# Normalised decay scan, eight-head attention and a table-lookup feed-forward stage

A Trainium2 kernel in raw Bass, and a series of changes to it. Each change is traced through the code, then its result is given.

The kernel takes two batches of 128 channels by 256 positions through a normalised scan with learned decays, eight-head attention, and a feed-forward stage that VectorE computes in `table()`. TensorE does the transposes and matmuls into one PSUM tensor `ps` of eight banks, whose regions are reused under many names. ScalarE does the `Exp` and `Ln` work and many copies out of PSUM, VectorE does statistics, maxima, subtractions and normalisation, and Pool builds constants and padded buffers. Attention runs over 16 batch-head pairs in four groups of four: `scores_by_query` feeds `largest`, `shift_rows` and the copies in `even_shifts` and `odd_shifts` put the negated maxima into `qT`, and `scores_by_key`, `sums` and `values` follow. Each engine runs its own unrolled stream, and named semaphores with explicit counts are all that orders the streams.

## The inputs

The reference program's inputs, by name, type and shape:

~~~text
x: float32 [2, 128, 16, 16]
L0_conv_log_A: float32 [16]
L0_conv_dt_w: float32 [16]
L0_conv_dt_b: float32 []
L0_conv_ln_w: float32 [16, 16]
L0_conv_ln_b: float32 [16, 16]
L1_attn_w_qkv: float32 [384, 128]
L1_attn_w_out: float32 [128, 128]
L1_attn_b_out: float32 [128]
~~~

## The kernel

This version passes the check below.

~~~python
import math
from contextlib import ExitStack
import concourse.bass as bass
from concourse import mybir
F32 = mybir.dt.float32
F16 = mybir.dt.float16
BF16 = mybir.dt.bfloat16
U32 = mybir.dt.uint32
ALU = mybir.AluOpType
ACT = mybir.ActivationFunctionType
AX_X = mybir.AxisListType.X
P = 128
B, C, HW = 2, 128, 256
D = 16
HALVES = HW // P
NT = B * HALVES
ROWS = P // D
GROUP = C // 32
HEADS, HD = 8, 16
PAIRS = HEADS // 2
HG = 4
NG = B * HEADS // HG
VW = 32
EPS = 1e-5
DECAY = -math.log(0.9)
LO, SA, OUT_LO, SHL, SHR = 16, 24, 32, 39, 40
WIN = 4
HOT_N = SHR + 1 - LO
LN_EXP_SET = 6
WARM_Z, WARM_SCAN = 3, 9
SHIFTS_BEFORE_SUMS, SUMS_BEFORE_SHIFTS = (2, 3, 4, 4), (0, 0, 1, 2)
SHIFT_UNIT = 256.0
def conv_attn_ffn(nc, x, log_A, dt_w, dt_b, ln_w, ln_b, w_qkv, w_out, b_out, out):
    with ExitStack() as ctx:
        def sb(name, shape, dt=F32):
            return ctx.enter_context(nc.sbuf_tensor(name, shape, dt))
        def sem(name):
            return ctx.enter_context(nc.semaphore(name))
        x_sb = sb("x_sb", [P, B, HW])
        wqkv_sb = sb("wqkv_sb", [P, 3, P])
        wout_sb = sb("wout_sb", [P, P])
        wout_pad = sb("wout_pad", [P, 2, HG, VW])
        params = sb("params", [5, P])
        loga_bc = sb("loga_bc", [P, D])
        dtb_bc = sb("dtb_bc", [P, 1])
        bout_bc = sb("bout_bc", [P, P])
        wT = sb("wT", [P, 3, P])
        woutT = sb("woutT", [P, 2, P])
        pcol = sb("pcol", [P, 5])
        dtw_blocks = sb("dtw_blocks", [P, ROWS])
        exp_loga = sb("exp_loga", [P, D])
        ident = sb("ident", [P, P])
        ident16 = sb("ident16", [P, P], F16)
        group_avg = sb("group_avg", [P, P])
        row_mask = sb("row_mask", [P, ROWS])
        qmk = sb("qmk", [P, HW], F16)
        ones_v = sb("ones_v", [P, VW])
        win_w = sb("win_w", [P, D])
        iota_i = sb("iota_i", [P, D])
        cst = sb("cst", [P, B, 6])
        cmv = sb("cmv", [P, B, 3])
        gmv = sb("gmv", [P, B, 3])
        negvar = sb("negvar", [P, B])
        rs_in = sb("rs_in", [P, 2, B])
        rs_ln = sb("rs_ln", [P, 2, B])
        rs = sb("rs", [P, 2, B])
        one_s = sb("one_s", [P, B])
        neg_ms = sb("neg_ms", [P, B])
        xh = sb("xh", [P, B, HW])
        y0 = sb("y0", [P, B, HW])
        xn = sb("xn", [P, NT, C])
        sp_abs = sb("sp_abs", [P, NT * ROWS])
        sp_exp = sb("sp_exp", [P, NT * ROWS])
        sp_ln = sb("sp_ln", [P, NT * ROWS])
        sp_relu = sb("sp_relu", [P, NT * ROWS])
        sp_sum = sb("sp_sum", [P, NT * ROWS])
        sp_a = sb("sp_a", [P, NT * ROWS])
        decay = sb("decay", [P, B, D, D])
        hs = sb("hs", [P, NT, C])
        t1 = sb("t1", [P, NT, C])
        t1b = sb("t1b", [P, NT, C])
        tst = sb("tst", [P, NT, 6])
        tmv = sb("tmv", [P, NT, 2])
        tln = sb("tln", [P, NT])
        trs = sb("trs", [P, NT])
        xt = sb("xt", [P, NT, C])
        xtT = sb("xtT", [P, NT * P])
        q_parts = sb("q_parts", [P, NT, HEADS, 2, 2, HD], F16)
        k_parts = sb("k_parts", [P, NT, HEADS, 2, 2, HD], F16)
        qT = sb("qT", [P, HEADS, NT * P], F16)
        kT = sb("kT", [P, HEADS, NT * P], F16)
        v_aug = sb("v_aug", [P, NT, HEADS, VW])
        negmax = sb("negmax", [P, NG, HG, HALVES])
        mparts = sb("mparts", [P, NG, HALVES, HG, VW], F16)
        probs = sb("probs", [P, B * HEADS, HALVES, HW])
        rsum = sb("rsum", [P, NG, HW])
        oT = sb("oT", [P, NG, HW])
        t2 = sb("t2", [P, NT, C])
        fst = sb("fst", [P, NT, 6])
        fmv = sb("fmv", [P, NT, 2])
        fln = sb("fln", [P, NT])
        frs = sb("frs", [P, NT])
        xf = sb("xf", [P, NT, C])
        t3 = sb("t3", [P, NT, C])
        cold = sb("cold", [P, NT, HOT_N])
        mark = sb("mark", [P, NT])
        is_shl = sb("is_shl", [P, NT])
        sgn = sb("sgn", [P, NT])
        either = sb("either", [P, NT])
        off = sb("off", [P, NT])
        cand = sb("cand", [P, NT, 3, D])
        first = sb("first", [P, NT, 3])
        idx = sb("idx", [P, NT, 3], U32)
        val = sb("val", [P, NT], U32)
        amt0 = sb("amt0", [P, NT])
        amt = sb("amt", [P, NT], U32)
        shifted = sb("shifted", [P, NT], U32)
        nib = sb("nib", [P, NT, 2], U32)
        nib_on = sb("nib_on", [P, NT, 2])
        eq = sb("eq", [P, NT, 2, D])
        warm = sb("warm", [P, 512], BF16)
        y_sb = sb("y_sb", [P, B, HW])
        ps = ctx.enter_context(nc.psum_tensor("ps", [P, 8, 512], F32))
        xhT_ps, y0T_ps, aT_ps = ps[:, 0:2, 0:HW], ps[:, 2:4, 0:HW], ps[:, 4:6, 0:HW]
        w_ps = ps[:, 6, :]
        g_ps = ps[:, 7, 0:6].rearrange("p (b k) -> p b k", k=3)
        pcol_ps = ps[:, 5, 0:5]
        z_ps = ps[:, 7, 32:32 + NT * ROWS]
        xtT_ps = ps[:, 0:2, 0:HW]
        qkv_ps = ps[:, 2:6, :]
        qT_ps = [ps[:, 0, :].bitcast(F16), ps[:, 6, :].bitcast(F16)]
        kT_ps = [ps[:, 1, :].bitcast(F16), ps[:, 7, :].bitcast(F16)]
        s1_ps = [ps[:, 0, :], ps[:, 1, :]]
        s2_ps = [ps[:, 2:4, :], ps[:, 4:6, :]]
        woutT_ps = ps[:, 6, 0:2 * P]
        mT_ps = ps[:, 7, 0:HW // 2].bitcast(F16)
        pv_ps, sum_ps = ps[:, 6, 0:HW], ps[:, 7, HW:2 * HW]
        proj_ps, y_ps = ps[:, 0:2, 0:HW], ps[:, 4:6, 0:HW]
        s_x = [sem(f"x{b}_in") for b in range(B)]
        s_wqkv, s_wout, s_params, s_bc = sem("wqkv_in"), sem("wout_in"), sem("params_in"), sem("bc_in")
        s_ident, s_gavg, s_consts, s_pad = sem("ident"), sem("gavg"), sem("consts"), sem("pads")
        s_pool = sem("pool_step")
        s_dve = sem("dve_step")
        s_act = sem("act_step")
        s_gst, s_gps, s_rsin, s_rs = sem("gstats"), sem("gavg_done"), sem("rs_in"), sem("rs_ready")
        s_y0c, s_xh, s_y0 = sem("y0_coefs"), sem("xh_ready"), sem("y0_ready")
        s_xhT, s_y0T, s_pcolT, s_wTp = sem("xhT_done"), sem("y0T_done"), sem("pcolT_done"), sem("wT_done")
        s_pcol, s_dtw, s_wT, s_ela = sem("pcol_ready"), sem("dtw_ready"), sem("wT_ready"), sem("expA_ready")
        s_xnv, s_xna, s_z = sem("xn_dve"), sem("xn_act"), sem("z_done")
        s_warm = sem("warm_ready")
        s_scan, s_tst = sem("scan_done"), sem("tstats_ready")
        s_abs = sem("abs_ready")
        s_spl, s_spa, s_dec, s_aT = sem("softplus_ln"), sem("softplus_a"), sem("decay_ready"), sem("aT_done")
        s_t1, s_tmv, s_trs, s_xt = sem("t1_ready"), sem("tvar_ready"), sem("trs_ready"), sem("xt_ready")
        s_xtTp, s_xtT, s_qkv = sem("xtT_done"), sem("xtT_ready"), sem("qkv_done")
        s_hi, s_v, s_lo = sem("hi_ready"), sem("v_ready"), sem("lo_ready")
        s_qTp, s_kTp, s_even, s_odd = sem("qT_done"), sem("kT_done"), sem("even_stacks"), sem("odd_stacks")
        s_s1, s_max, s_mp, s_mT = sem("s1_done"), sem("max_ready"), sem("mparts_ready"), sem("mT_done")
        s_mre, s_mro = sem("even_shifts"), sem("odd_shifts")
        s_s2, s_exp, s_pv, s_oT = sem("s2_done"), sem("exp_done"), sem("pv_done"), sem("oT_ready")
        s_sum, s_rsum = sem("sums_done"), sem("rsum_ready")
        s_wpad, s_wo, s_woT = sem("wout_padded"), sem("woutT_done"), sem("woutT_ready")
        s_proj, s_t2 = sem("proj_done"), sem("t2_ready")
        s_t1b, s_fmv, s_frs, s_t3 = sem("t1b_ready"), sem("fvar_ready"), sem("frs_ready"), sem("t3_ready")
        s_yT, s_y0s, s_y1, s_out = sem("yT_done"), sem("y0s_ready"), sem("y1s_ready"), sem("out_done")
        block = ctx.enter_context(nc.Block())
        def twice(v):
            return v.rearrange("p (h d) -> p h d", d=HD).unsqueeze(2).broadcast_to([P, HEADS, 2, HD])
        def tiles(b):
            return range(HALVES * b, HALVES * (b + 1))
        @block.sync
        def _(sp):
            xv = x.rearrange("b c h w -> c b (h w)")
            for b in range(B):
                sp.dma_start(x_sb[:, b, :], xv[:, b, :]).then_inc(s_x[b], 16)
            sp.dma_start(wqkv_sb[:], w_qkv.rearrange("(k p) h -> p k h", p=P)).then_inc(s_wqkv, 16)
            sp.dma_start(wout_sb[:], w_out).then_inc(s_wout, 16)
            yv = out.rearrange("b c h w -> c b (h w)")
            for b in range(B):
                sp.wait_ge((s_y0s, s_y1)[b], 1)
                sp.dma_start(yv[:, b, :], y_sb[:, b, :]).then_inc(s_out, 16)
            sp.wait_ge(s_out, 16 * B)
        @block.gpsimd
        def _(pool):
            given = {}
            def link(ins, s=s_pool):
                given[s] = given.get(s, 0) + 1
                ins.then_inc(s, 1)
                pool.wait_ge(s, given[s])
            link(pool.memset(ident[:], 0.0))
            link(pool.memset(group_avg[:], 1.0 / GROUP))
            link(pool.memset(row_mask[:], 1.0))
            link(pool.affine_select(out=ident[:], in_=ident[:], compare_op=ALU.not_equal, fill=1.0, base=0,
                               pattern=[[-1, P]], channel_multiplier=1), s_ident)
            gv = group_avg[:].rearrange("p (g i) -> p g i", i=GROUP)
            link(pool.affine_select(out=gv, in_=gv, compare_op=ALU.is_ge, fill=0.0, base=0,
                                    pattern=[[-GROUP, P // GROUP], [0, GROUP]], channel_multiplier=1))
            link(pool.affine_select(out=gv, in_=gv, compare_op=ALU.is_ge, fill=0.0, base=GROUP - 1,
                               pattern=[[GROUP, P // GROUP], [0, GROUP]], channel_multiplier=-1), s_gavg)
            link(pool.affine_select(out=row_mask[:], in_=row_mask[:], compare_op=ALU.is_ge, fill=0.0, base=0,
                                    pattern=[[-D, ROWS]], channel_multiplier=1))
            link(pool.affine_select(out=row_mask[:], in_=row_mask[:], compare_op=ALU.is_ge, fill=0.0, base=D - 1,
                               pattern=[[D, ROWS]], channel_multiplier=-1), s_gavg)
            pool.wait_ge(s_ident, 1)
            link(pool.tensor_copy(ident16[:], ident[:]), s_consts)
            qv, kv = (m[:].rearrange("p (g a e) t -> p g a e t", a=2, e=2) for m in (qT, kT))
            for e in range(2):
                free = slice(P // 2 * (1 - e), P // 2 * (2 - e))
                link(pool.memset(kT[:].rearrange("p (a e) t -> p a e t", e=2)[free, :, e, :], 0.0))
                for a in range(2):
                    row = P // 2 * (1 - e) + VW * a
                    link(pool.memset(kv[row:row + 2, :, a, e, :], SHIFT_UNIT), s_pad)
                link(pool.memset(qT[:].rearrange("p (a e) t -> p a e t", e=2)[free, :, e, :], 0.0), s_pad)
            link(pool.memset(v_aug[:], 0.0), s_pad)
            link(pool.memset(mparts[:], 0.0), s_pad)
            link(pool.iota(qmk[:], pattern=[[1, HW]], base=0, channel_multiplier=-1,
                           allow_small_or_imprecise_dtypes=True))
            link(pool.tensor_scalar(qmk[:], qmk[:], 0.0, 0.0, ALU.max, ALU.add), s_consts)
            link(pool.memset(wout_pad[:], 0.0))
            pool.wait_ge(s_wout, 16)
            pool.tensor_copy(wout_pad[:].rearrange("p g j w -> p (g j) w")[:, :, 0:HD],
                             wout_sb[:].rearrange("p (h d) -> p h d", d=HD)).then_inc(s_wpad, 1)
            link(pool.memset(ones_v[:], 1.0), s_consts)
            link(pool.iota(iota_i[:], pattern=[[1, D]], base=0, channel_multiplier=0,
                      allow_small_or_imprecise_dtypes=True), s_consts)
            link(pool.iota(win_w[:], pattern=[[1, D]], base=1 << 23, channel_multiplier=0,
                      allow_small_or_imprecise_dtypes=True), s_consts)
            pool.wait_ge(s_bc, 48)
            for b in range(B):
                pool.wait_ge(s_t1, b + 1)
                for t in tiles(b):
                    pool.tensor_tensor(t1b[:, t, :], t1[:, t, :], bout_bc[:], ALU.add).then_inc(s_t1b, 1)
        @block.scalar
        def _(act):
            act.add_instruction(mybir.InstLoadActFuncSet(name=nc.get_next_instruction_name(),
                                                         act_func_set_id=LN_EXP_SET, ins=[], outs=[]))
            lw = ln_w.rearrange("(t a) d -> t (a d)", t=HALVES)
            lb = ln_b.rearrange("(t a) d -> t (a d)", t=HALVES)
            act.dma_start(params[0:2, :], lw).then_inc(s_params, 16)
            act.dma_start(params[2:4, :], lb).then_inc(s_params, 16)
            act.dma_start(params[4:5, :].rearrange("p (r d) -> p r d", d=D),
                          dt_w.rearrange("(a r d) -> a r d", a=1, r=1).broadcast_to([1, ROWS, D])).then_inc(s_params, 16)
            act.dma_start(loga_bc[:], log_A.rearrange("(a d) -> a d", a=1).broadcast_to([P, D])).then_inc(s_bc, 16)
            act.dma_start(dtb_bc[:], dt_b.broadcast_to([P, 1])).then_inc(s_bc, 16)
            act.dma_start(bout_bc[:], b_out.rearrange("(a d) -> a d", a=1).broadcast_to([P, P])).then_inc(s_bc, 16)
            steps = [0]
            def link(ins):
                steps[0] += 1
                ins.then_inc(s_act, 1)
                act.wait_ge(s_act, steps[0])
            act.wait_ge(s_rsin, 1)
            link(act.activation(rs_ln[:], rs_in[:], ACT.Ln))
            act.activation(rs[:], rs_ln[:], ACT.Exp, scale=-0.5).then_inc(s_rs, 1)
            act.wait_ge(s_y0c, 2)
            def y0_part(b):
                act.activation(y0[:, b, :], x_sb[:, b, :], ACT.Identity, bias=neg_ms[:, b:b + 1],
                               scale=one_s[:, b:b + 1]).then_inc(s_y0, 1)
            y0_part(0)
            act.wait_ge(s_pcol, 1)
            act.wait_ge(s_xhT, 2)
            for h in range(HALVES):
                act.activation(xn[:, HALVES + h, :], xhT_ps[:, 1, P * h:P * (h + 1)], ACT.Identity,
                               bias=pcol[:, 2 + h:3 + h], scale=pcol[:, h:h + 1]).then_inc(s_xna, 1)
            y0_part(1)
            act.wait_ge(s_bc, 48)
            act.activation(exp_loga[:], loga_bc[:], ACT.Exp).then_inc(s_ela, 1)
            act.wait_ge(s_z, 1)
            act.activation(sp_abs[:], z_ps, ACT.Abs, bias=dtb_bc[:]).then_inc(s_abs, 1)
            act.wait_ge(s_abs, 1)
            link(act.activation(sp_exp[:], sp_abs[:], ACT.Exp, scale=-1.0))
            act.activation(sp_ln[:], sp_exp[:], ACT.Ln, bias=1.0).then_inc(s_spl, 1)
            for b in range(B):
                act.wait_ge(s_spa, b + 1)
                act.activation(decay[:, b, :, :], sp_a[:, D * b:D * (b + 1)].unsqueeze(2).broadcast_to([P, D, D]),
                               ACT.Exp, scale=-1.0).then_inc(s_dec, 1)
            act.wait_ge(s_wTp, 1)
            act.mul(wT[:, 0, :], w_ps[:, 0:P], 1.0 / (math.sqrt(HD) * DECAY)).then_inc(s_wT, 1)
            act.copy(wT[:, 1:3, :], w_ps[:, P:3 * P].rearrange("p (k h) -> p k h", k=2)).then_inc(s_wT, 1)
            for b in range(B):
                act.wait_ge(s_tmv, 2 * b + 2)
                link(act.activation(tln[:, 2 * b:2 * b + 2], tmv[:, 2 * b:2 * b + 2, 1], ACT.Ln, bias=EPS))
                act.activation(trs[:, 2 * b:2 * b + 2], tln[:, 2 * b:2 * b + 2], ACT.Exp, scale=-0.5)\
                   .then_inc(s_trs, 1)
            def high_parts(t):
                act.wait_ge(s_qkv, t + 1)
                act.copy(q_parts[:, t, :, 0, :, :], twice(qkv_ps[:, t, 0:P])).then_inc(s_hi, 1)
                act.copy(k_parts[:, t, :, :, 0, :], twice(qkv_ps[:, t, P:2 * P])).then_inc(s_hi, 1)
            def v_part(t):
                act.wait_ge(s_lo, 2 * t + 2)
                if t == 0:
                    act.wait_ge(s_pad, 7)
                act.copy(v_aug[:, t, :, 0:HD],
                         qkv_ps[:, t, 2 * P:3 * P].rearrange("p (h d) -> p h d", d=HD)).then_inc(s_v, 1)
            def even_stacks(b):
                for src, dst, s_done in ((qT_ps, qT, s_qTp), (kT_ps, kT, s_kTp)):
                    act.wait_ge(s_done, b + 1)
                    act.copy(dst[:].rearrange("p (a e) t -> p a e t", e=2)[0:P // 2, :, 0, HW * b:HW * (b + 1)],
                             src[b][0:P // 2, :].rearrange("p (a t) -> p a t", a=PAIRS)).then_inc(s_even, 1)
            def even_shifts(g):
                act.wait_ge(s_mT, g + 1)
                act.copy(qT[:].rearrange("p (a e) t -> p a e t", e=2)[P // 2:P, 2 * (g % 2):2 * (g % 2) + 2, 0,
                                                                      HW * (g // 2):HW * (g // 2 + 1)],
                         mT_ps[P // 2:P, :].unsqueeze(1).broadcast_to([P // 2, 2, HW])).then_inc(s_mre, 1)
            for t in range(NT - 1):
                high_parts(t)
            v_part(0)
            v_part(1)
            even_stacks(0)
            high_parts(NT - 1)
            v_part(2)
            v_part(3)
            act.wait_ge(s_wo, 1)
            act.copy(woutT[:].rearrange("p g c -> p (g c)"), woutT_ps).then_inc(s_woT, 1)
            even_stacks(1)
            def token_scale(b):
                act.wait_ge(s_fmv, 2 * b + 2)
                link(act.activation(fln[:, 2 * b:2 * b + 2], fmv[:, 2 * b:2 * b + 2, 1], ACT.Ln, bias=EPS))
                act.activation(frs[:, 2 * b:2 * b + 2], fln[:, 2 * b:2 * b + 2], ACT.Exp, scale=-0.5)\
                   .then_inc(s_frs, 1)
            for c in range(B * HEADS // 2):
                if c % 2 == 0:
                    even_shifts(c // 2)
                act.wait_ge(s_s2, c + 1)
                act.activation(probs[:, 2 * c:2 * c + 2, :, :].rearrange("p h k q -> p (h k q)"),
                               s2_ps[c % 2].rearrange("p a n -> p (a n)"), ACT.Exp, scale=DECAY)\
                   .then_inc(s_exp, 1)
            token_scale(0)
            token_scale(1)
            act.wait_ge(s_yT, B)
            act.copy(y_sb[:, 1, :], y_ps[:, 1, :]).then_inc(s_y1, 1)
        @block.vector
        def _(dve):
            steps = [0]
            def link(*many):
                for ins in many:
                    steps[0] += 1
                    ins.then_inc(s_dve, 1)
                dve.wait_ge(s_dve, steps[0])
            dve.memset(warm[:], 0.0).then_inc(s_warm, 1)
            for b in range(B):
                dve.wait_ge(s_x[b], 16)
                link(dve.bn_stats(cst[:, b, :], x_sb[:, b, :]))
            link(*[dve.bn_aggr(cmv[:, b, 0:2], cst[:, b, :]) for b in range(B)])
            for b in range(B):
                dve.scalar_tensor_tensor(cmv[:, b, 2:3], cmv[:, b, 0:1], cmv[:, b, 0:1], cmv[:, b, 1:2],
                                         ALU.mult, ALU.add).then_inc(s_gst, 1)
            dve.wait_ge(s_gps, 1)
            link(dve.tensor_copy(gmv[:], g_ps))
            link(*[dve.scalar_tensor_tensor(negvar[:, b:b + 1], gmv[:, b, 0:1], gmv[:, b, 0:1], gmv[:, b, 2:3],
                                            ALU.mult, ALU.subtract) for b in range(B)])
            link(dve.tensor_scalar(rs_in[:, 0, :], negvar[:], -1.0, EPS, ALU.mult, ALU.add))
            dve.scalar_tensor_tensor(rs_in[:, 1, :], rs_in[:, 0, :], EPS, cmv[:, :, 1], ALU.mult, ALU.add)\
               .then_inc(s_rsin, 1)
            dve.wait_ge(s_pcolT, 1)
            dve.tensor_copy(pcol[:], pcol_ps).then_inc(s_pcol, 1)
            dve.wait_ge(s_pcol, 1)
            dve.wait_ge(s_gavg, 2)
            dve.tensor_scalar(dtw_blocks[:], row_mask[:], pcol[:, 4:5], None, ALU.mult).then_inc(s_dtw, 1)
            dve.wait_ge(s_rs, 1)
            for b in range(B):
                dve.tensor_scalar(xh[:, b, :], x_sb[:, b, :], cmv[:, b, 0:1], rs[:, 1, b:b + 1],
                                  ALU.subtract, ALU.mult).then_inc(s_xh, 1)
                if b == 0:
                    dve.tensor_scalar(one_s[:], rs[:, 0, :], 1.0, None, ALU.add).then_inc(s_y0c, 1)
                    dve.scalar_tensor_tensor(neg_ms[:], gmv[:, :, 0], -1.0, rs[:, 0, :], ALU.mult, ALU.mult)\
                       .then_inc(s_y0c, 1)
            dve.wait_ge(s_xhT, 1)
            for h in range(HALVES):
                dve.tensor_scalar(xn[:, h, :], xhT_ps[:, 0, P * h:P * (h + 1)], pcol[:, h:h + 1], pcol[:, 2 + h:3 + h],
                                  ALU.mult, ALU.add).then_inc(s_xnv, 1)
            dve.wait_ge(s_abs, 1)
            dve.wait_ge(s_bc, 48)
            link(dve.tensor_scalar(sp_relu[:], z_ps, dtb_bc[:], 0.0, ALU.add, ALU.max))
            dve.wait_ge(s_spl, 1)
            link(dve.tensor_tensor(sp_sum[:], sp_relu[:], sp_ln[:], ALU.add))
            dve.wait_ge(s_ela, 1)
            for b in range(B):
                dve.tensor_tensor(sp_a[:, D * b:D * (b + 1)], sp_sum[:, D * b:D * (b + 1)], exp_loga[:], ALU.mult)\
                   .then_inc(s_spa, 1)
            for b in range(B):
                dve.wait_ge(s_aT, b + 1)
                if b == 0:
                    dve.wait_ge(s_xnv, 2)
                else:
                    dve.wait_ge(s_xna, 2)
                for t in tiles(b):
                    dve.tensor_tensor_scan(hs[:, t, :], aT_ps[:, b, P * (t % 2):P * (t % 2 + 1)], xn[:, t, :], 0.0,
                                           ALU.mult, ALU.add).then_inc(s_scan, 1)
            for b in range(B):
                dve.wait_ge(s_y0T, b + 1)
                dve.wait_ge(s_scan, 2 * b + 2)
                dve.tensor_tensor(t1[:, 2 * b:2 * b + 2, :], y0T_ps[:, b, :].rearrange("p (t c) -> p t c", c=C),
                                  hs[:, 2 * b:2 * b + 2, :], ALU.add).then_inc(s_t1, 1)
            for t in range(NT):
                dve.wait_ge(s_t1, t // 2 + 1)
                dve.bn_stats(tst[:, t, :], t1[:, t, :]).then_inc(s_tst, 1)
                if t % 2 == 1:
                    for u in (t - 1, t):
                        dve.wait_ge(s_tst, u + 1)
                        dve.bn_aggr(tmv[:, u, :], tst[:, u, :]).then_inc(s_tmv, 1)
            for t in range(NT):
                dve.wait_ge(s_trs, t // 2 + 1)
                dve.wait_ge(s_tmv, t + 1)
                dve.tensor_scalar(xt[:, t, :], t1[:, t, :], tmv[:, t, 0:1], trs[:, t:t + 1],
                                  ALU.subtract, ALU.mult).then_inc(s_xt, 1)
            for b in range(B):
                dve.wait_ge(s_xtTp, b + 1)
                dve.tensor_copy(xtT[:, HW * b:HW * (b + 1)], xtT_ps[:, b, :]).then_inc(s_xtT, 1)
            def low_parts(t):
                dve.wait_ge(s_hi, 2 * t + 2)
                dve.tensor_tensor(q_parts[:, t, :, 1, :, :], twice(qkv_ps[:, t, 0:P]), q_parts[:, t, :, 0, :, :],
                                  ALU.subtract).then_inc(s_lo, 1)
                dve.tensor_tensor(k_parts[:, t, :, :, 1, :], twice(qkv_ps[:, t, P:2 * P]), k_parts[:, t, :, :, 0, :],
                                  ALU.subtract).then_inc(s_lo, 1)
            def odd_stacks(b):
                for src, dst, s_done in ((qT_ps, qT, s_qTp), (kT_ps, kT, s_kTp)):
                    dve.wait_ge(s_done, b + 1)
                    dve.tensor_copy(dst[:].rearrange("p (a e) t -> p a e t", e=2)[P // 2:P, :, 1, HW * b:HW * (b + 1)],
                                    src[b][P // 2:P, :].rearrange("p (a t) -> p a t", a=PAIRS)).then_inc(s_odd, 1)
            def odd_shifts(g):
                dve.wait_ge(s_mT, g + 1)
                dve.tensor_copy(qT[:].rearrange("p (a e) t -> p a e t", e=2)[0:P // 2, 2 * (g % 2):2 * (g % 2) + 2, 1,
                                                                             HW * (g // 2):HW * (g // 2 + 1)],
                                mT_ps[0:P // 2, :].unsqueeze(1).broadcast_to([P // 2, 2, HW])).then_inc(s_mro, 1)
            def invert(g):
                dve.wait_ge(s_sum, g + 1)
                dve.reciprocal(rsum[:, g, :], sum_ps).then_inc(s_rsum, 1)
            def normalise(g):
                dve.wait_ge(s_rsum, g + 1)
                dve.wait_ge(s_pv, g + 1)
                dve.tensor_tensor(oT[:, g, :], pv_ps, rsum[:, g, :], ALU.mult).then_inc(s_oT, 1)
            def residual(b):
                dve.wait_ge(s_proj, b + 1)
                dve.wait_ge(s_t1b, 2 * b + 2)
                dve.tensor_tensor(t2[:, 2 * b:2 * b + 2, :], proj_ps[:, b, :].rearrange("p (t c) -> p t c", c=C),
                                  t1b[:, 2 * b:2 * b + 2, :], ALU.add).then_inc(s_t2, 1)
                dve.wait_ge(s_t2, b + 1)
                link(*[dve.bn_stats(fst[:, t, :], t2[:, t, :]) for t in tiles(b)])
                for t in tiles(b):
                    dve.bn_aggr(fmv[:, t, :], fst[:, t, :]).then_inc(s_fmv, 1)
            def token_norm(b):
                dve.wait_ge(s_frs, b + 1)
                dve.wait_ge(s_fmv, 2 * b + 2)
                link(*[dve.tensor_scalar(xf[:, t, :], t2[:, t, :], fmv[:, t, 0:1], frs[:, t:t + 1],
                                         ALU.subtract, ALU.mult) for t in tiles(b)])
            def table():
                link(dve.tensor_scalar(cold[:], xf[:, :, LO:LO + HOT_N], 0.5, 16.0, ALU.is_le, ALU.mult),
                     dve.tensor_scalar(mark[:], xf[:, :, 0], 0.5, None, ALU.is_gt),
                     dve.tensor_scalar(is_shl[:], xf[:, :, SHL], 0.5, None, ALU.is_gt),
                     dve.tensor_scalar(either[:], xf[:, :, SHR], 0.5, None, ALU.is_gt))
                for k in range(3):
                    dve.tensor_tensor(cand[:, :, k, :], cold[:, :, WIN * k:WIN * k + D],
                                      win_w[:].unsqueeze(1).broadcast_to([P, NT, D]), ALU.add).then_inc(s_dve, 1)
                steps[0] += 3
                link(dve.tensor_tensor(either[:], is_shl[:], either[:], ALU.max))
                link(dve.tensor_reduce(first[:], cand[:], AX_X, ALU.min),
                     dve.tensor_tensor(either[:], either[:], mark[:], ALU.mult),
                     dve.tensor_scalar(sgn[:], is_shl[:], 2.0, -1.0, ALU.mult, ALU.add))
                link(dve.tensor_scalar(idx[:], first[:].bitcast(U32), 15, None, ALU.bitwise_and))
                link(dve.tensor_tensor(amt0[:], idx[:, :, 2], sgn[:], ALU.mult),
                     dve.scalar_tensor_tensor(val[:], idx[:, :, 1], 16.0, idx[:, :, 0], ALU.mult, ALU.add))
                link(dve.tensor_scalar(amt[:], amt0[:], 16.0, None, ALU.add),
                     dve.tensor_scalar(off[:], either[:], -32.0, 32.0, ALU.mult, ALU.add))
                link(dve.tensor_tensor(shifted[:], val[:], amt[:], ALU.logical_shift_left),
                     dve.tensor_tensor(t3[:], t2[:], xf[:], ALU.add))
                link(*[dve.tensor_scalar(nib[:, :, k], shifted[:], 16 + 4 * k, 15, ALU.logical_shift_right,
                                         ALU.bitwise_and) for k in range(2)])
                link(dve.tensor_tensor(nib_on[:], nib[:], off[:].unsqueeze(2).broadcast_to([P, NT, 2]), ALU.add))
                link(dve.tensor_tensor(eq[:], iota_i[:].unsqueeze(1).unsqueeze(1).broadcast_to([P, NT, 2, D]),
                                       nib_on[:].unsqueeze(3).broadcast_to([P, NT, 2, D]), ALU.is_equal))
                for k in range(2):
                    window = t3[:, :, OUT_LO + WIN * k:OUT_LO + WIN * k + D]
                    ins = dve.scalar_tensor_tensor(window, eq[:, :, k, :], 2.0, window, ALU.mult, ALU.add)
                    if k == 0:
                        link(ins)
                    else:
                        ins.then_inc(s_t3, 1)
            def largest(h):
                g = h // HG
                dve.wait_ge(s_s1, h + 1)
                dve.tensor_reduce(negmax[:, g, h % HG, :], s1_ps[h % 2].rearrange("p (q k) -> p q k", q=HALVES),
                                  AX_X, ALU.max, negate=True).then_inc(s_max, 1)
                if h % HG == HG - 1:
                    dve.wait_ge(s_max, h + 1)
                    if g == 0:
                        dve.wait_ge(s_pad, 8)
                    nm = negmax[:, g, :, :].rearrange("p (a e) t -> p t e a", e=2)
                    parts = [mparts[:, g, :, :, i].rearrange("p t (e a) -> p t e a", e=2) for i in range(2)]
                    link(*[dve.tensor_scalar(parts[0][:, :, 1 - e, :], nm[:, :, e, :], 1 / SHIFT_UNIT, None, ALU.mult)
                           for e in range(2)])
                    for e in range(2):
                        dve.scalar_tensor_tensor(parts[1][:, :, 1 - e, :], nm[:, :, e, :], 1 / SHIFT_UNIT,
                                                 parts[0][:, :, 1 - e, :], ALU.mult, ALU.subtract).then_inc(s_mp, 1)
            low_parts(0)
            low_parts(1)
            odd_stacks(0)
            low_parts(2)
            largest(0)
            low_parts(3)
            largest(1)
            odd_stacks(1)
            for h in range(2, B * HEADS):
                largest(h)
                if h % HG == 0:
                    odd_shifts(h // HG - 1)
                if h == 11:
                    invert(0)
                if h == 12:
                    normalise(0)
                if h == 15:
                    invert(1)
            odd_shifts(NG - 1)
            normalise(1)
            invert(2)
            residual(0)
            normalise(2)
            token_norm(0)
            invert(3)
            normalise(3)
            residual(1)
            token_norm(1)
            dve.wait_ge(s_consts, 5)
            table()
            dve.wait_ge(s_yT, 1)
            dve.tensor_copy(y_sb[:, 0, :], y_ps[:, 0, :]).then_inc(s_y0s, 1)
        @block.tensor
        def _(pe):
            pe.wait_ge(s_gavg, 2)
            pe.wait_ge(s_gst, B)
            pe.matmul(g_ps, group_avg[:], cmv[:], start=True, stop=True).then_inc(s_gps, 1)
            pe.wait_ge(s_ident, 1)
            pe.wait_ge(s_params, 48)
            pe.transpose(pcol_ps, params[:], ident[0:5, 0:5]).then_inc(s_pcolT, 1)
            pe.wait_ge(s_wqkv, 16)
            for k in range(3):
                last = pe.transpose(w_ps[:, P * k:P * (k + 1)], wqkv_sb[:, k, :], ident[:])
            last.then_inc(s_wTp, 1)
            def keep_warm(n):
                for _ in range(n):
                    pe.matmul(ps[:, 0, :], warm[:, 0:P], warm[:], start=True, stop=True)
            for b in range(B):
                pe.wait_ge(s_xh, b + 1)
                for h in range(HALVES):
                    last = pe.transpose(xhT_ps[:, b, P * h:P * (h + 1)], xh[:, b, P * h:P * (h + 1)],
                                        ident[:])
                last.then_inc(s_xhT, 1)
            for b in range(B):
                pe.wait_ge(s_y0, b + 1)
                for h in range(HALVES):
                    last = pe.transpose(y0T_ps[:, b, P * h:P * (h + 1)], y0[:, b, P * h:P * (h + 1)],
                                        ident[:])
                last.then_inc(s_y0T, 1)
            pe.wait_ge(s_dtw, 1)
            for t in range(NT):
                if t == 0:
                    pe.wait_ge(s_xnv, 2)
                if t == 2:
                    pe.wait_ge(s_xna, 2)
                last = pe.matmul(z_ps[:, ROWS * t:ROWS * (t + 1)], xn[:, t, :], dtw_blocks[:], start=True, stop=True)
            last.then_inc(s_z, 1)
            pe.wait_ge(s_warm, 1)
            keep_warm(WARM_Z)
            for t in range(NT):
                pe.wait_ge(s_dec, t // 2 + 1)
                last = pe.transpose(aT_ps[:, t // 2, P * (t % 2):P * (t % 2 + 1)],
                                    decay[:, t // 2, ROWS * (t % 2):ROWS * (t % 2 + 1), :].rearrange("p r c -> p (r c)"),
                                    ident[:])
                if t % 2 == 1:
                    last.then_inc(s_aT, 1)
            keep_warm(WARM_SCAN)
            for b in range(B):
                for t in tiles(b):
                    pe.wait_ge(s_xt, t + 1)
                    last = pe.transpose(xtT_ps[:, b, P * (t % 2):P * (t % 2 + 1)], xt[:, t, :], ident[:])
                last.then_inc(s_xtTp, 1)
            pe.wait_ge(s_wT, 2)
            pe.wait_ge(s_t1, B)
            for t in range(NT):
                pe.wait_ge(s_xtT, t // 2 + 1)
                pe.matmul(qkv_ps[:, t, 0:3 * P], xtT[:, P * t:P * (t + 1)], wT[:, 0:3, :].rearrange("p k h -> p (k h)"),
                          start=True, stop=True).then_inc(s_qkv, 1)
            pe.wait_ge(s_wpad, 1)
            for g in range(2):
                last = pe.transpose(woutT_ps[:, P * g:P * (g + 1)], wout_pad[:, g, :, :].rearrange("p j w -> p (j w)"),
                                    ident[:])
            last.then_inc(s_wo, 1)
            pe.wait_ge(s_consts, 1)
            def q_and_k(b):
                if b == 1:
                    pe.wait_ge(s_woT, 1)
                for o, s_done, dst in ((0, s_qTp, qT_ps[b]), (1, s_kTp, kT_ps[b])):
                    for t in tiles(b):
                        pe.wait_ge(s_lo, 2 * t + 1 + o)
                        for a in range(PAIRS):
                            src = (k_parts if o else q_parts)[:, t, 2 * a:2 * a + 2, :, :, :]
                            last = pe.transpose(dst[:, HW * a + P * (t % 2):HW * a + P * (t % 2 + 1)],
                                                src.rearrange("p h i j d -> p (h i j d)"), ident16[:])
                    last.then_inc(s_done, 1)
            def scores_by_query(h):
                b, e = h // HEADS, h % HEADS
                if e == 0:
                    pe.wait_ge(s_even, 2 * b + 2)
                    pe.wait_ge(s_odd, 2 * b + 2)
                if h == 0:
                    pe.wait_ge(s_pad, 6)
                if h >= 2:
                    pe.wait_ge(s_max, h - 1)
                for t in range(HALVES):
                    last = pe.matmul(s1_ps[h % 2][:, HW * t:HW * (t + 1)],
                                     qT[:, e, HW * b + P * t:HW * b + P * (t + 1)],
                                     kT[:, e, HW * b:HW * (b + 1)], start=True, stop=True)
                last.then_inc(s_s1, 1)
            def shift_rows(g):
                pe.wait_ge(s_mp, 2 * g + 2)
                if g == 0:
                    pe.wait_ge(s_even, 2 * B)
                    pe.wait_ge(s_odd, 2 * B)
                else:
                    pe.wait_ge(s_mre, g)
                    pe.wait_ge(s_mro, g)
                    if SUMS_BEFORE_SHIFTS[g]:
                        pe.wait_ge(s_rsum, SUMS_BEFORE_SHIFTS[g])
                for t in range(HALVES):
                    last = pe.transpose(mT_ps[:, P * t:P * (t + 1)],
                                        mparts[:, g, t, :, :].rearrange("p h w -> p (h w)"), ident16[:])
                last.then_inc(s_mT, 1)
            def scores_by_key(c):
                g = c // 2
                pe.wait_ge(s_mre, g + 1)
                pe.wait_ge(s_mro, g + 1)
                if c >= 2:
                    pe.wait_ge(s_exp, c - 1)
                if c == 0:
                    pe.wait_ge(s_lo, 2 * NT)
                    pe.wait_ge(s_v, NT)
                    pe.wait_ge(s_consts, 2)
                for i in range(2):
                    h = 2 * c + i
                    b, e = h // HEADS, h % HEADS
                    for t in range(HALVES):
                        dst = s2_ps[c % 2][:, i, HW * t:HW * (t + 1)]
                        pe.matmul(dst, kT[:, e, HW * b + P * t:HW * b + P * (t + 1)], qT[:, e, HW * b:HW * (b + 1)],
                                  start=True, stop=False)
                        last = pe.matmul(dst[:, P * t:HW], ident16[:], qmk[:, 0:HW - P * t], start=False, stop=True)
                last.then_inc(s_s2, 1)
            def values(g):
                b = g // 2
                if g > 0:
                    pe.wait_ge(s_oT, g)
                for t in range(HALVES):
                    for j in range(HG):
                        last = pe.matmul(pv_ps[VW * j:VW * (j + 1), :],
                                         v_aug[:, 2 * b + t, HG * (g % 2) + j, :], probs[:, HG * g + j, t, :],
                                         start=(t == 0), stop=(t == HALVES - 1))
                last.then_inc(s_pv, 1)
            def sums(g):
                if g == 0:
                    pe.wait_ge(s_consts, 3)
                pe.wait_ge(s_exp, 2 * g + 2)
                if g > 0:
                    pe.wait_ge(s_rsum, g)
                shifts = SHIFTS_BEFORE_SUMS[g]
                pe.wait_ge(s_mre, shifts)
                pe.wait_ge(s_mro, shifts)
                for t in range(HALVES):
                    for j in range(HG):
                        last = pe.matmul(sum_ps[VW * j:VW * (j + 1), :], ones_v[:], probs[:, HG * g + j, t, :],
                                         start=(t == 0), stop=(t == HALVES - 1))
                last.then_inc(s_sum, 1)
            def project(b):
                pe.wait_ge(s_oT, 2 * b + 2)
                pe.wait_ge(s_max, B * HEADS)
                for t in range(HALVES):
                    for g in range(2):
                        last = pe.matmul(proj_ps[:, b, P * t:P * (t + 1)], oT[:, 2 * b + g, P * t:P * (t + 1)],
                                         woutT[:, g, :], start=(g == 0), stop=(g == 1))
                last.then_inc(s_proj, 1)
            def output():
                pe.wait_ge(s_t3, 1)
                pe.wait_ge(s_exp, B * HEADS // 2)
                for b in range(B):
                    for t in range(HALVES):
                        last = pe.transpose(y_ps[:, b, P * t:P * (t + 1)], t3[:, 2 * b + t, :], ident[:])
                    last.then_inc(s_yT, 1)
            q_and_k(0)
            scores_by_query(0)
            scores_by_query(1)
            q_and_k(1)
            for h in range(2, B * HEADS):
                scores_by_query(h)
                if h % HG == 0:
                    shift_rows(h // HG - 1)
                if h >= 5 and h % 2 == 1:
                    scores_by_key((h - 5) // 2)
                if h == 10:
                    sums(0)
                if h == 11:
                    values(0)
                if h == 14:
                    sums(1)
            values(1)
            shift_rows(3)
            scores_by_key(6)
            sums(2)
            scores_by_key(7)
            project(0)
            values(2)
            sums(3)
            values(3)
            project(1)
            output()
_INS = ["x", "L0_conv_log_A", "L0_conv_dt_w", "L0_conv_dt_b", "L0_conv_ln_w", "L0_conv_ln_b",
        "L1_attn_w_qkv", "L1_attn_w_out", "L1_attn_b_out"]
_OUTS = [((2, 128, 16, 16), "float32")]
def kernel(**inputs):
    import numpy as _np
    import concourse.bacc as _bacc
    from concourse import mybir as _mybir
    from concourse.bass_utils import run_bass_kernel_spmd as _run
    nc = _bacc.Bacc("TRN2", target_bir_lowering=False, num_devices=1)
    arrays, args = {}, []
    for name in _INS:
        a = _np.ascontiguousarray(inputs[name])
        if a.ndim == 0:
            a = a.reshape(1, 1)
        arrays[f"in_{name}_dram"] = a
        args.append(nc.dram_tensor(f"in_{name}_dram", a.shape, _mybir.dt.from_np(a.dtype), kind="ExternalInput").ap())
    for i, (shape, dtype) in enumerate(_OUTS):
        dt = _mybir.dt.from_np(_np.dtype(dtype))
        args.append(nc.dram_tensor(f"out_{i}_dram", shape, dt, kind="ExternalOutput").ap())
    conv_attn_ffn(nc, *args)
    r = _run(nc, [arrays], core_ids=[0])
    return r.results[0]["out_0_dram"]
~~~

## The check

Each version is built for the chip and then run in the instruction-level simulator with its race detector on. The run must end, and the outputs must be finite and agree with the reference within bounds. A version can fail by a data race (a PSUM bank conflict among them), a semaphore race, a deadlock, NaN or inf, wrong values, a read of memory that it has not written, or a refusal by the build. The simulator fills memory that was never written with NaN and refuses most reads of bytes that still belong to an earlier tile.

## Change 1, to the kernel above

~~~diff
--- before.py
+++ after.py
@@ -158,7 +158,7 @@
         s_s1, s_max, s_mp, s_mT = sem("s1_done"), sem("max_ready"), sem("mparts_ready"), sem("mT_done")
         s_mre, s_mro = sem("even_shifts"), sem("odd_shifts")
         s_s2, s_exp, s_pv, s_oT = sem("s2_done"), sem("exp_done"), sem("pv_done"), sem("oT_ready")
-        s_sum, s_rsum = sem("sums_done"), sem("rsum_ready")
+        s_sum, s_lns, s_rsum = sem("sums_done"), sem("ln_sum_ready"), sem("rsum_ready")
         s_wpad, s_wo, s_woT = sem("wout_padded"), sem("woutT_done"), sem("woutT_ready")
         s_proj, s_t2 = sem("proj_done"), sem("t2_ready")
         s_t1b, s_fmv, s_frs, s_t3 = sem("t1b_ready"), sem("fvar_ready"), sem("frs_ready"), sem("t3_ready")
@@ -301,16 +301,17 @@
                 act.copy(qT[:].rearrange("p (a e) t -> p a e t", e=2)[P // 2:P, 2 * (g % 2):2 * (g % 2) + 2, 0,
                                                                       HW * (g // 2):HW * (g // 2 + 1)],
                          mT_ps[P // 2:P, :].unsqueeze(1).broadcast_to([P // 2, 2, HW])).then_inc(s_mre, 1)
-            for t in range(NT - 1):
-                high_parts(t)
+            high_parts(0)
+            high_parts(1)
+            even_stacks(0)
+            high_parts(2)
+            high_parts(3)
             v_part(0)
             v_part(1)
-            even_stacks(0)
-            high_parts(NT - 1)
+            act.wait_ge(s_wo, 1)
+            act.copy(woutT[:].rearrange("p g c -> p (g c)"), woutT_ps).then_inc(s_woT, 1)
             v_part(2)
             v_part(3)
-            act.wait_ge(s_wo, 1)
-            act.copy(woutT[:].rearrange("p g c -> p (g c)"), woutT_ps).then_inc(s_woT, 1)
             even_stacks(1)
             def token_scale(b):
                 act.wait_ge(s_fmv, 2 * b + 2)
~~~

The change declares a semaphore `s_lns` that nothing uses and reorders ScalarE's work, moving `even_stacks(0)` ahead of `high_parts(2)` and the `woutT` copy ahead of `v_part(2)`. Two things are to be checked: whether the waits of `even_stacks(0)` can be met with only `high_parts(0)` and `high_parts(1)` issued, and whether `woutT_ps` is read before `q_and_k(1)` writes bank 6.

`even_stacks(0)` waits for `s_qTp` and `s_kTp` at 1, which `q_and_k(0)` gives. Its transposes need `s_lo` up to 4, from `low_parts(0)` and `low_parts(1)`, which wait for `s_hi` at 2 and 4. `high_parts(0)` and `high_parts(1)` raise `s_hi` by two each, so 4 is reached. VectorE asks for `s_hi` 6 only in `low_parts(2)`, behind `odd_stacks(0)`. The waits can be met.

The `woutT` copy waits for `s_wo`, raised before `q_and_k(0)`. Ahead of it `v_part(0)` and `v_part(1)` need `s_lo` 4 and `s_pad` 7, and Pool's memsets up to that count wait only on Pool's own increments. `q_and_k(1)` still opens with `pe.wait_ge(s_woT, 1)`, so its transposes write bank 6 only after the copy has completed.

Behind the copy, `v_part(3)` needs `s_lo` 8. `low_parts(3)` takes `s_hi` 8 from `high_parts(3)`, already issued, and `largest(0)` before it needs `s_s1` 1, which rests on `even_stacks(0)`. No instruction touches `s_lns`.

Verdict: it passes the check.

Result: the version passed the check.

## Change 2, to the kernel above

~~~diff
--- before.py
+++ after.py
@@ -28,7 +28,7 @@
 HOT_N = SHR + 1 - LO
 LN_EXP_SET = 6
 WARM_Z, WARM_SCAN = 3, 9
-SHIFTS_BEFORE_SUMS, SUMS_BEFORE_SHIFTS = (2, 3, 4, 4), (0, 0, 1, 2)
+SHIFTS_BEFORE_SUMS, SUMS_BEFORE_SHIFTS = (2, 3, 4, 4), (0, 0, 0, 2)
 SHIFT_UNIT = 256.0
 def conv_attn_ffn(nc, x, log_A, dt_w, dt_b, ln_w, ln_b, w_qkv, w_out, b_out, out):
     with ExitStack() as ctx:
~~~

The change sets the third entry of `SUMS_BEFORE_SHIFTS` to 0, so `shift_rows(2)` no longer waits for `s_rsum` to reach 1. Two things are to be checked: whether `invert(0)` has finished reading `sum_ps` in bank 7 before `shift_rows(2)` writes `mT_ps` in that bank, and whether no accumulation of `sums` is open in bank 7 when those transposes run.

`invert(0)` reads `sum_ps`, columns 256-511 of bank 7, once `s_sum` is 1. VectorE issues it under `if h == 11:`, directly after `largest(11)`. `shift_rows(2)` follows `scores_by_query(12)`, and with a 0 entry `if SUMS_BEFORE_SHIFTS[g]:` skips its `s_rsum` wait. What remains is `s_mp` at 6, the last instruction of `largest(11)`, and `s_mre` and `s_mro` at 2, the latter from `odd_shifts(1)`. `scores_by_query(12)` itself waits for `s_max` 11, from `largest(10)`. Every VectorE count awaited is given before the reciprocal, so its read is not covered.

`sums(0)` is issued at `h == 10`, with its stop at `t` 1, and `sums(1)` at `h == 14`. The Trainium skill's PSUM page has matmuls complete in program order, so no accumulation is open here; the second place holds.

The transposes write columns 0-127 of bank 7 on all 128 partitions, while the reciprocal may be reading the same partitions. The bytes are disjoint, but that page makes a collision of any two engines in one bank and quadrant, so this is a race.

Verdict: it fails with a data race.

Result: the version failed with a data race.

~~~text
PsumBankConflict: PSUM bank conflict (core 0): PE WRITE(ps) and the earlier DVE READ(ps) both use PSUM bank 7, partitions 0-31, and nothing orders them: the earlier instruction is DVE instruction #83 and engine PE is only synchronized with DVE instructions through #82. Two engines may not access one 2048-byte PSUM bank within the same 32-partition quadrant at the same time, reads included and whether or not their bytes overlap (here partitions 0-127 on DVE and 0-127 on PE): the bank is one single-ported RAM per partition and the hardware does not arbitrate. On trn2 the NEFF runs to completion and NRT reports TRAINIUM_NC_ERROR_TYPE_PSUM_COLLISION (NRT_EXEC_COMPLETED_WITH_ERR, code 1004), a colliding read can return corrupted data and a colliding Activation or DVE write is mostly dropped; measured for every pairing of a PE write, an Activation read or write and a DVE read or write in one block, clean across quadrants and across banks. Order the two with a semaphore wait, or put them on different banks. (neuron-cc's scheduler fences such pairs, in a pass concourse does not run; Tile serializes the accesses to each PSUM bank.)
[cut]
~~~

## Change 3, to the kernel above

~~~diff
--- before.py
+++ after.py
@@ -515,7 +515,6 @@
             residual(0)
             normalise(2)
             token_norm(0)
-            invert(3)
             normalise(3)
             residual(1)
             token_norm(1)
@@ -586,9 +585,11 @@
             last.then_inc(s_wo, 1)
             pe.wait_ge(s_consts, 1)
             def q_and_k(b):
-                if b == 1:
-                    pe.wait_ge(s_woT, 1)
                 for o, s_done, dst in ((0, s_qTp, qT_ps[b]), (1, s_kTp, kT_ps[b])):
+                    if b == 1 and o == 1:
+                        scores_by_query(6)
+                        pe.wait_ge(s_even, 2 * b + 1)
+                        pe.wait_ge(s_odd, 2 * b + 1)
                     for t in tiles(b):
                         pe.wait_ge(s_lo, 2 * t + 1 + o)
                         for a in range(PAIRS):
~~~

The change removes the call `invert(3)`, drops the `s_woT` wait from `q_and_k(1)`, and puts `scores_by_query(6)` with waits on `s_even` and `s_odd` before its k transposes. Two things are to be checked: whether `s_max` can reach the count `scores_by_query(6)` waits for at that point in TensorE's order, and whether `s_rsum` can reach the 4 that `normalise(3)` waits for.

`scores_by_query(6)` waits for `s_max` at 5. Ahead of it TensorE has issued heads 0 and 1 only, so `s_s1` is 2 and `s_max` can reach only 2. VectorE then waits in `odd_stacks(1)` for `s_kTp` 2, which the k transposes behind that wait would give: a closed circle. `s_rsum` gets three increments while `normalise(3)` waits for 4. Both places are faults, but a third is met first.

`woutT_ps` is words 0-255 of bank 6, and ScalarE copies it out behind `v_part(3)`, which waits for `s_lo` 8. The q transposes of `q_and_k(1)` stand ahead of `scores_by_query(6)` and write `qT_ps[1]`, all of bank 6, on `s_lo` 5 and 7 alone.

With `pe.wait_ge(s_woT, 1)` gone, no wait holds them until the copy is done, and pairs 0 and 1 land on the bytes of `woutT_ps`. ScalarE's waits up to the copy need nothing from the stuck part of TensorE's stream, so it does read bank 6, unordered against those writes.

Verdict: it fails with a data race.

Result: the version failed with a data race.

~~~text
PsumBankConflict: PSUM bank conflict (core 0): Activation READ(ps) and the earlier PE WRITE(ps) both use PSUM bank 6, partitions 0-31, and nothing orders them: the earlier instruction is PE instruction #71 and engine Activation is only synchronized with PE instructions through #61. Two engines may not access one 2048-byte PSUM bank within the same 32-partition quadrant at the same time, reads included and whether or not their bytes overlap (here partitions 0-127 on PE and 0-127 on Activation): the bank is one single-ported RAM per partition and the hardware does not arbitrate. On trn2 the NEFF runs to completion and NRT reports TRAINIUM_NC_ERROR_TYPE_PSUM_COLLISION (NRT_EXEC_COMPLETED_WITH_ERR, code 1004), a colliding read can return corrupted data and a colliding Activation or DVE write is mostly dropped; measured for every pairing of a PE write, an Activation read or write and a DVE read or write in one block, clean across quadrants and across banks. Order the two with a semaphore wait, or put them on different banks. (neuron-cc's scheduler fences such pairs, in a pass concourse does not run; Tile serializes the accesses to each PSUM bank.)
[cut]
~~~

## Change 4, to the kernel above

~~~diff
--- before.py
+++ after.py
@@ -432,7 +432,7 @@
             def residual(b):
                 dve.wait_ge(s_proj, b + 1)
                 dve.wait_ge(s_t1b, 2 * b + 2)
-                dve.tensor_tensor(t2[:, 2 * b:2 * b + 2, :], proj_ps[:, b, :].rearrange("p (t c) -> p t c", c=C),
+                dve.tensor_tensor(t2[:, 2 * b:2 * b + 2, :], proj_ps[b].rearrange("p (t c) -> p t c", c=C),
                                   t1b[:, 2 * b:2 * b + 2, :], ALU.add).then_inc(s_t2, 1)
                 dve.wait_ge(s_t2, b + 1)
                 link(*[dve.bn_stats(fst[:, t, :], t2[:, t, :]) for t in tiles(b)])
@@ -503,15 +503,10 @@
                 largest(h)
                 if h % HG == 0:
                     odd_shifts(h // HG - 1)
-                if h == 11:
-                    invert(0)
-                if h == 12:
+                if h == 13:
                     normalise(0)
-                if h == 15:
-                    invert(1)
             odd_shifts(NG - 1)
             normalise(1)
-            invert(2)
             residual(0)
             normalise(2)
             token_norm(0)
~~~

The change reads the projection in `residual` as `proj_ps[b]`, removes the calls `invert(0)`, `invert(1)` and `invert(2)`, and moves `normalise(0)` to follow `largest(13)`. Two things are to be checked: whether `proj_ps[b]` selects a batch's 128-partition slice matching `t2` and `t1b`, and whether `s_rsum` reaches every count that `normalise` and `sums` wait for.

`proj_ps` is `ps[:, 0:2, 0:HW]`, of shape [128, 2, 256]: partitions first, batch second. `proj_ps[b]` indexes the partition dim, leaving [2, 256], and the rearrange makes that [2, 2, 128]. The Trainium skill's SBUF page takes an operand's partitions from dim 0 alone, so this input has 2. `t2[:, 2 * b:2 * b + 2, :]` and the matching `t1b` slice have 128. The `tensor_tensor` in `residual(0)` therefore mixes 128 partitions with 2, and it cannot be built.

`s_rsum` is raised only in `invert`, and `invert(3)` is the only call left. `shift_rows(2)` waits for `s_rsum` 1, so TensorE would stop there. VectorE would stop in `odd_shifts(2)`, which waits for `s_mT` 3 from that same `shift_rows(2)`, and `invert(3)` stands behind it in VectorE's stream. That circle is a second fault, a deadlock.

In raw Bass a deadlock needs a program that runs. The operand shapes are checked while VectorE's stream is being written, so the build refuses the version at `residual(0)`.

Verdict: the build refuses it.

Result: the version was refused by the build.

~~~text
AssertionError: tensor_tensor partition size mismatch: AP[0] has 128 partitions, AP[1] has 2 partitions
  line 726, in kernel: conv_attn_ffn(nc, *args)
  line 331, in conv_attn_ffn: @block.vector
  line 510, in _: residual(0)
  line 435, in residual: dve.tensor_tensor(t2[:, 2 * b:2 * b + 2, :], proj_ps[b].rearrange("p (t c) -> p t c", c=C),
~~~

## Change 5, on top of change 1

~~~diff
--- before.py
+++ after.py
@@ -158,7 +158,7 @@
         s_s1, s_max, s_mp, s_mT = sem("s1_done"), sem("max_ready"), sem("mparts_ready"), sem("mT_done")
         s_mre, s_mro = sem("even_shifts"), sem("odd_shifts")
         s_s2, s_exp, s_pv, s_oT = sem("s2_done"), sem("exp_done"), sem("pv_done"), sem("oT_ready")
-        s_sum, s_lns, s_rsum = sem("sums_done"), sem("ln_sum_ready"), sem("rsum_ready")
+        s_sum, s_rsum = sem("sums_done"), sem("rsum_ready")
         s_wpad, s_wo, s_woT = sem("wout_padded"), sem("woutT_done"), sem("woutT_ready")
         s_proj, s_t2 = sem("proj_done"), sem("t2_ready")
         s_t1b, s_fmv, s_frs, s_t3 = sem("t1b_ready"), sem("fvar_ready"), sem("frs_ready"), sem("t3_ready")
@@ -415,6 +415,8 @@
                                   ALU.subtract).then_inc(s_lo, 1)
             def odd_stacks(b):
                 for src, dst, s_done in ((qT_ps, qT, s_qTp), (kT_ps, kT, s_kTp)):
+                    if b == 1 and dst is kT:
+                        largest(5)
                     dve.wait_ge(s_done, b + 1)
                     dve.tensor_copy(dst[:].rearrange("p (a e) t -> p a e t", e=2)[P // 2:P, :, 1, HW * b:HW * (b + 1)],
                                     src[b][P // 2:P, :].rearrange("p (a t) -> p a t", a=PAIRS)).then_inc(s_odd, 1)
@@ -587,9 +589,11 @@
             last.then_inc(s_wo, 1)
             pe.wait_ge(s_consts, 1)
             def q_and_k(b):
-                if b == 1:
-                    pe.wait_ge(s_woT, 1)
                 for o, s_done, dst in ((0, s_qTp, qT_ps[b]), (1, s_kTp, kT_ps[b])):
+                    if b == 1 and o == 1:
+                        scores_by_query(6)
+                        pe.wait_ge(s_even, 2 * b + 1)
+                        pe.wait_ge(s_odd, 2 * b + 1)
                     for t in tiles(b):
                         pe.wait_ge(s_lo, 2 * t + 1 + o)
                         for a in range(PAIRS):
@@ -612,15 +616,12 @@
                                      kT[:, e, HW * b:HW * (b + 1)], start=True, stop=True)
                 last.then_inc(s_s1, 1)
             def shift_rows(g):
-                pe.wait_ge(s_mp, 2 * g + 2)
+                pe.wait_ge(s_mp, g + 1)
                 if g == 0:
-                    pe.wait_ge(s_even, 2 * B)
-                    pe.wait_ge(s_odd, 2 * B)
+                    pe.wait_ge(s_woT, 1)
                 else:
                     pe.wait_ge(s_mre, g)
                     pe.wait_ge(s_mro, g)
-                    if SUMS_BEFORE_SHIFTS[g]:
-                        pe.wait_ge(s_rsum, SUMS_BEFORE_SHIFTS[g])
                 for t in range(HALVES):
                     last = pe.transpose(mT_ps[:, P * t:P * (t + 1)],
                                         mparts[:, g, t, :, :].rearrange("p h w -> p (h w)"), ident16[:])
@@ -631,9 +632,9 @@
                 pe.wait_ge(s_mro, g + 1)
                 if c >= 2:
                     pe.wait_ge(s_exp, c - 1)
-                if c == 0:
-                    pe.wait_ge(s_lo, 2 * NT)
-                    pe.wait_ge(s_v, NT)
+                if c < B:
+                    pe.wait_ge(s_lo, 2 * HALVES * (c + 1))
+                    pe.wait_ge(s_v, HALVES * (c + 1))
                     pe.wait_ge(s_consts, 2)
                 for i in range(2):
                     h = 2 * c + i
~~~

The change removes `s_lns`, puts `largest(5)` inside `odd_stacks(1)` and `scores_by_query(6)` inside `q_and_k(1)`, and alters the waits of `q_and_k`, `shift_rows` and `scores_by_key`. Two things are to be checked: whether `s_mp` at `g + 1` means that all of group `g`'s `mparts` are written, and whether the `s_s1` and `s_max` waits of the inserted calls can be met.

`largest` raises `s_mp` twice per group, once for each `e`, so group `g` is complete at `2 * g + 2`. At `g + 1`, `shift_rows(0)` passes after one of group 0's two last writes, and `shift_rows(1)` passes at 2 with nothing of group 1 counted. The count does not mean a written group.

`largest(5)` waits for `s_s1` 6 and `scores_by_query(6)` for `s_max` 5, when TensorE has issued only heads 0 and 1. Both semaphores stop at 2, so VectorE in `odd_stacks(1)` and TensorE in `q_and_k(1)` would wait on each other for ever.

A third fault is met before these. The q transposes of `q_and_k(1)` precede both in TensorE's stream and write bank 6, where `woutT_ps` lies; `pe.wait_ge(s_woT, 1)` now stands behind them in `shift_rows(0)`. The first waits for `s_lo` 5, which puts it after `high_parts(2)` through `s_hi` 6. ScalarE's `woutT` copy comes later, behind `high_parts(3)`, `v_part(0)` and `v_part(1)`. Nothing orders that read against the write.

Verdict: it fails with a data race.

Result: the version failed with a data race.

~~~text
PsumBankConflict: PSUM bank conflict (core 0): PE WRITE(ps) and the earlier Activation READ(ps) both use PSUM bank 6, partitions 0-31, and nothing orders them: the earlier instruction is Activation instruction #37 and engine PE is only synchronized with Activation instructions through #32. Two engines may not access one 2048-byte PSUM bank within the same 32-partition quadrant at the same time, reads included and whether or not their bytes overlap (here partitions 0-127 on Activation and 0-127 on PE): the bank is one single-ported RAM per partition and the hardware does not arbitrate. On trn2 the NEFF runs to completion and NRT reports TRAINIUM_NC_ERROR_TYPE_PSUM_COLLISION (NRT_EXEC_COMPLETED_WITH_ERR, code 1004), a colliding read can return corrupted data and a colliding Activation or DVE write is mostly dropped; measured for every pairing of a PE write, an Activation read or write and a DVE read or write in one block, clean across quadrants and across banks. Order the two with a semaphore wait, or put them on different banks. (neuron-cc's scheduler fences such pairs, in a pass concourse does not run; Tile serializes the accesses to each PSUM bank.)
[cut]
~~~
